# A change to a kernel

A Trainium2 kernel in Tile for eight cores. Each change is traced through the code before it is run; then its result is given, and at the end why.

## The inputs

From the reference program:

~~~python
kernel_name = 'mk_adj_ffn_d1_adj_r2_58df77'
~~~

The reference program's inputs, by name, type and shape, before any split over the cores:

~~~text
x: bfloat16 [3327, 256]
adj: bfloat16 [3327, 3327]
L0_gnn_W: bfloat16 [4, 64, 64]
L0_gnn_V: bfloat16 [4, 2, 64, 1]
L0_gnn_enc_bn_gamma: bfloat16 [256]
L0_gnn_enc_bn_beta: bfloat16 [256]
L0_gnn_enc_mlp_W: bfloat16 [256, 256]
L0_gnn_enc_mlp_b: bfloat16 [256]
L0_gnn_enc_mlp_bn_gamma: bfloat16 [256]
L0_gnn_enc_mlp_bn_beta: bfloat16 [256]
L0_gnn_dec_mlp_W: bfloat16 [256, 256]
L0_gnn_dec_mlp_b: bfloat16 [256]
L0_gnn_dec_mlp_bn_gamma: bfloat16 [256]
L0_gnn_dec_mlp_bn_beta: bfloat16 [256]
L0_ffn_Wg: bfloat16 [256, 8]
L0_ffn_bg: bfloat16 [8]
L0_ffn_W1: bfloat16 [8, 256, 1024]
L0_ffn_b1: bfloat16 [8, 1024]
L0_ffn_W2: bfloat16 [8, 1024, 256]
L0_ffn_b2: bfloat16 [8, 256]
~~~

## The kernel

This version passes the check below. Parts that the changes do not touch are left out, as marked.

~~~python
import concourse.bass as bass
import concourse.tile as tile
from concourse import mybir
dt = mybir.dt
ALU = mybir.AluOpType
AF = mybir.ActivationFunctionType
BF, F32 = dt.bfloat16, dt.float32
N, F, H = 3327, 256, 4
NT = 26
L = 416
# ... lines 11 to 16 stand in the diff
def kernel(tc, ins, outs):
    nc = tc.nc
    V, S, G, T = nc.vector, nc.scalar, nc.gpsimd, nc.tensor
    out = outs[0]
    pid = nc.partition_id()
    i0 = pid * 384
    c0 = nc.s_assert_within(3072 + 32 * pid - (pid // 4), 3072, 3295,
                            skip_runtime_bounds_check_because="pid is in range(8)")
    x, adj = ins["x"], ins["adj"]
    from contextlib import ExitStack
    es = ExitStack()
    with es:
        es.enter_context(nc.allow_low_precision(reason="bf16 intermediates"))
        cst = es.enter_context(tc.sbuf_pool(name="cst", bufs=1))
        sm = es.enter_context(tc.sbuf_pool(name="sm", bufs=1))
        big = es.enter_context(tc.sbuf_pool(name="big", bufs=1))
        W1 = big.tile([128, E, 2, FF], BF, name="W1")
# ... lines 34 to 36 left out
        W2a = big.tile([128, 4, 8, F], BF, name="W2a")
# ... lines 38 to 42 left out
        xl = cst.tile([128, 4, F], BF, name="xl")
        nc.sync.dma_start(out=xl[:, 0:3, :], in_=x[bass.ds(i0, 384), :].rearrange("(k p) f -> p k f", p=128))
        nc.sync.dma_start(out=xl[0:32, 3, :], in_=x[bass.ds(c0, 32), :])
        def load_adj(a, b):
            nc.sync.dma_start_transpose(out=P[:, a:b, 0, 0:384], in_=adj[bass.ds(i0, 384), a * 128:b * 128])
            nc.sync.dma_start_transpose(out=P[:, a:b, 0, 384:416], in_=adj[bass.ds(c0, 32), a * 128:b * 128])
# ... lines 49 to 52 left out
        for r in range(2):
            nc.scalar.dma_start(out=Vr[64 * r:64 * r + 64], in_=Vv[r].unsqueeze(0).to_broadcast([64, 2, 2, 64]))
        names = ["enc_bn_gamma", "enc_bn_beta", "enc_mlp_b", "enc_mlp_bn_gamma", "enc_mlp_bn_beta",
                 "dec_mlp_b", "dec_mlp_bn_gamma", "dec_mlp_bn_beta"]
        rows = p0p.tile([128, 128], BF, name="rows")
        We = p0p.tile([128, 2, F], BF, name="We")
        Wd = p0p.tile([128, 2, F], BF, name="Wd")
        Wg = cst.tile([128, 2, E], BF, name="Wg")
        bgb = cst.tile([128, E], BF, name="bgb")
        b2 = cst.tile([E, F], BF, name="b2")
        ident = cst.tile([128, 128], BF, name="ident")
        inv256 = p0p.tile([128, 128], BF, name="inv256")
        Wf = p00p.tile([128, 2, 8], F32, name="Wf")
        Wbd = p0p.tile([128, 2, 128], BF, name="Wbd")
        zero = p0p.tile([128, 128], BF, name="zero")
# ... lines 68 to 73 stand in the diff
        mvl = sm.tile([128, 4, 2], F32, name="mvl")
        warm = sm.tile([128, 4], F32, name="warm")
        warmb = cst.tile([128, L], BF, name="warmb")
        V.memset(warmb[:], 0.0)
        def rsqrt(dst, src_var, eps):
            V.tensor_scalar(dst, src_var, eps, None, ALU.add)
            G.tensor_tensor(dst, dst, mhalf[:, 0:dst.shape[1]], op=ALU.pow)
        with tc.psum_pool(name="acc", bufs=1) as accp:
            acc = [accp.tile([128, 512], F32, name=f"acc{c}") for c in range(2)]
            sums = accp.tile([128, 4, H], F32, name="sums")
            gram = accp.tile([128, 512], F32, name="gram")
            ps = tc.psum_pool(name="ps", bufs=2)
            psp = ps.__enter__()
            order = tc.manual_schedule(engines={nc.tensor.engine, nc.vector.engine, nc.scalar.engine})
            order.__enter__()
            G.memset(ident[:], 0.0)
            G.affine_select(out=ident[:], in_=ident[:], compare_op=ALU.not_equal, fill=1.0,
                            base=0, pattern=[[-1, 128]], channel_multiplier=1)
            G.memset(Wbd[:], 0.0)
# ... lines 93 to 96 left out
            G.memset(i256[:], 1.0 / 256)
            G.memset(mhalf[:], -0.5)
            G.memset(ones1[:], 1.0)
            V.memset(flags[:], 1.0)
            V.memset(flags[:, 4:5], 0.0)
            V.memset(rows[:], 0.0)
            V.memset(warm[:], 0.0)
            for c in range(2):
                for r in range(2):
                    q = slice(64 * r, 64 * r + 64)
                    G.tensor_copy(Wbd[q, c, r * 64:r * 64 + 64], Wn[q, c, :])
            prod = p00p.tile([128, 2, 2, 64], F32, name="prod")
            wvf = p00p.tile([128, 2, 2], F32, name="wvf")
            for w in range(2):
                V.tensor_tensor(prod[:, :, w, :], Wn[:], Vr[:, :, w, :], op=ALU.mult)
            V.reduce_sum(wvf[:], prod[:], axis=mybir.AxisListType.X)
            for r in range(2):
                for c in range(2):
                    q = slice(64 * r, 64 * r + 64)
# ... lines 116 to 118 left out
            xlT = cst.tile([128, 2, L], BF, name="xlT")
            tpl = [psp.tile([128, 512], BF, name=f"tpl{c}", tag="a") for c in range(2)]
            for c in range(2):
                for k, (l0, n) in enumerate(ITS):
                    T.transpose(tpl[c][:, l0:l0 + n], xl[:n, k, c * 128:(c + 1) * 128], ident[:n, :n])
                S.copy(xlT[:, c, :], tpl[c][:, 0:L])
# ... lines 125 to 127 left out
            for k, (l0, n) in enumerate(ITS):
                V.bn_stats(stl[:n, k, :], xl[:n, k, :])
            for k, (l0, n) in enumerate(ITS):
                V.bn_aggr(mvl[:n, k, :], stl[:n, k, :])
            rsl = sm.tile([128, 4], F32, name="rsl")
            tml = sm.tile([128, 4], F32, name="tml")
            V.tensor_scalar(tml[:], mvl[:, :, 1], 1e-5, None, ALU.add)
# ... lines 135 to 137 left out
            V.tensor_tensor(Wf[:], Wf[:], mwf[:].unsqueeze(1).to_broadcast([128, 2, 8]), op=ALU.subtract)
            V.tensor_copy(Wfc[:, 0], Wf[:])
            V.tensor_tensor(Wfc[:, 1], Wf[:], Wfc[:, 0], op=ALU.subtract)
            V.reciprocal(rsl[:], tml[:])
            fps = psp.tile([128, 4, 8], F32, name="fps", tag="b")
            for k, (l0, n) in enumerate(ITS):
                for i in range(4):
                    T.matmul(fps[:n, k, :], lhsT=xlT[:, i // 2, l0:l0 + n], rhs=Wfc[:, i % 2, i // 2, :],
                             start=(i == 0), stop=(i == 3))
            mw = psp.tile([128, F], F32, name="mw", tag="b")
            for c in range(2):
                T.matmul(mw[:, c * 128:c * 128 + 128], lhsT=inv256[:], rhs=Wbd[:, c, :], start=True, stop=True)
            fl = sm.tile([128, 2, 4, H], F32, name="fl")
# ... lines 151 to 157 left out
            with tc.collective(replica_groups=GROUPS, shared_outs=[F2[:, 0:24, :], F2c[:]], sems=1) as cc:
                (r1,) = cc.sems
                i1 = cc.remote_dma_broadcast_einops(F2[:, 0:24, :], fl[:, 1, 0:3, :], remote_sem=r1, repeat="R p k f -> S p (R k) f")
                i1 += cc.remote_dma_broadcast_einops(F2c[:], fl[0:32, 1, 3, :], remote_sem=r1, repeat="R p f -> S p R f")
                cc.wait_inc(r1, i1, acquire=[F2[:, 0:24, :], F2c[:]])
# ... lines 163 to 187 left out
            def emit_xw(k):
                l0, n = ITS[k]
# ... lines 190 to 237 left out
            with tc.collective(replica_groups=GROUPS, shared_outs=[XA[c][:, 0:24, :] for c in range(2)] +
                               [XwC[c][:] for c in range(2)], sems=1) as cc:
                (r2,) = cc.sems
                i2 = 0
                for c in range(2):
                    i2 += cc.remote_dma_broadcast_einops(XA[c][:, 0:24, :], XwL[:, c, 0:3, :], remote_sem=r2, repeat="R p k f -> S p (R k) f")
                    i2 += cc.remote_dma_broadcast_einops(XwC[c][:], XwL[0:32, c, 3, :], remote_sem=r2, repeat="R p f -> S p R f")
                cc.wait_inc(r2, i2, acquire=[XA[c][:, 0:24, :] for c in range(2)] + [XwC[c][:] for c in range(2)])
# ... lines 246 to 258 left out
            prm = cst.tile([128, 128], F32, name="prm")
# ... lines 260 to 264 left out
            Wgc = cst.tile([128, 2, 2, E], BF, name="Wgc")
# ... lines 266 to 269 left out
            eps5 = cst.tile([128, 1], F32, name="eps5")
            eps6 = cst.tile([128, 1], F32, name="eps6")
            G.memset(eps5[:], 1e-5)
            G.memset(eps6[:], 1e-6)
            def par(n, c):
                i = 2 * names.index(n) + c
                return prm[:, i:i + 1]
            def par2(n):
                i = 2 * names.index(n)
                return prm[:, i:i + 2]
            def prep0():
                V.tensor_copy(cnt[:], flags[:, bass.ds(pid, 1)])
                tp2 = psp.tile([128, 128], BF, name="tp2", tag="a")
                T.transpose(tp2[:], rows[:], ident[:])
                V.tensor_copy(prm[:], tp2[:])
                V.tensor_scalar(nb[:, 2:4], par2("dec_mlp_b"), -1.0, None, ALU.mult)
            def prep1():
                tp = psp.tile([128, 256], BF, name="tp", tag="a")
                for c in range(2):
                    T.transpose(tp[:, c * 128:(c + 1) * 128], Wbd[:, c, :], ident[:])
                V.tensor_copy(WbdT[:].rearrange("p a b -> p (a b)"), tp[:, 0:256])
            def prep2(src, dst):
                tp3 = psp.tile([128, 2, F], BF, name="tp3", tag="a")
                for a in range(2):
                    for c in range(2):
                        T.transpose(tp3[:, c, a * 128:(a + 1) * 128], src[:, a, c * 128:(c + 1) * 128], ident[:])
                V.tensor_copy(dst[:], tp3[:])
            def prep3():
                be1b = sm.tile([128, 2], BF, name="be1b")
# ... lines 299 to 304 left out
                V.tensor_tensor(benc[:], zb[:], par2("enc_mlp_b"), op=ALU.add)
                V.tensor_scalar(nb[:, 0:2], benc[:], -1.0, None, ALU.mult)
                V.tensor_scalar(cen[:], nb[:, 0:2], 0.0, None, ALU.max)
                V.tensor_scalar(zs[:], benc[:], 0.0, None, ALU.min)
                S.activation(zs[:], zs[:], AF.Exp)
            def prep4():
                V.tensor_tensor(cen[:], cen[:], zs[:], op=ALU.add)
                be2b = sm.tile([128, 2], BF, name="be2b")
                V.tensor_copy(be2b[:], par2("enc_mlp_bn_beta"))
                by = psp.tile([128, 2], F32, name="by", tag="a")
# ... lines 315 to 317 left out
            def prep5():
                mg = psp.tile([128, E], F32, name="mg", tag="a")
                for c in range(2):
                    T.matmul(mg[:], lhsT=inv256[:], rhs=Wg[:, c, :], start=(c == 0), stop=(c == 1))
                V.tensor_tensor(Wgb[:], Wg[:], mg[:].unsqueeze(1).to_broadcast([128, 2, E]), op=ALU.subtract)
                V.tensor_copy(Wgc[:, 0], Wgb[:])
                V.tensor_tensor(Wgc[:, 1], Wgb[:], Wgc[:, 0], op=ALU.subtract)
            ds, checked = {}, []
            def emit_check(t):
                d = chkp.tile([128, L], BF, name="d", bufs=4)
                V.tensor_scalar(d[:], P[:, t, 0, :], 0.0, 1.0, ALU.is_equal, ALU.subtract)
                G.tensor_tensor(d[:], d[:], P[:, t, 0, :], op=ALU.add)
                ds[t] = d
                checked.append(t)
            def emit_gram(t):
                d = ds.pop(t)
                for k, (l0, n) in enumerate(ITS):
                    T.matmul(gram[:n, l0:l0 + n], lhsT=d[:, l0:l0 + n], rhs=d[:, l0:l0 + n], start=False, stop=(t == NT - 1),
                             skip_group_check=True)
            def emit_flag():
                bad = chkp.tile([128, L], BF, name="bad")
                nbad = chkp.tile([128, 1], F32, name="nbad")
                nbadb = chkp.tile([128, 1], BF, name="nbadb")
                V.tensor_scalar(bad[:], gram[:, 0:L], 0.0, 0.0, ALU.not_equal, ALU.add, accum_out=nbad[:])
                V.tensor_copy(nbadb[:], nbad[:])
                fp = psp.tile([1, 1], F32, name="fp", tag="a")
                T.matmul(fp[:], lhsT=nbadb[:], rhs=ones1[:], start=True, stop=True)
                V.tensor_scalar(flag_i[:], fp[:], 0.0, None, ALU.not_equal)
            T.matmul(gram[:, 0:128], lhsT=zero[:], rhs=zero[:], start=True, stop=False, skip_group_check=True)
# ... lines 347 to 352 stand in the diff
            for t in range(NT):
                if 8 <= t < 24:
                    e = (t - 8) // 2
                    if t % 2 == 0:
                        G.tensor_copy(W1[0:1, e, 0, 0:1], P[0:1, t - 1, 0, 0:1])
                        nc.sync.dma_start(out=W1[:, e], in_=ins["L0_ffn_W1"][e].rearrange("(c p) f -> p c f", p=128))
                    elif e < 4:
                        G.tensor_copy(W2a[0:1, e, 0, 0:1], P[0:1, t - 1, 0, 0:1])
                        nc.sync.dma_start(out=W2a[:, e], in_=ins["L0_ffn_W2"][e].rearrange("(m p) f -> p m f", p=128))
                if t == 0:
                    emit_check(0)
                emit_mask(t)
                for _ in range(2 if t in (7, 10, 13, 16) else 1):
# ... lines 366 to 373 left out
                for tt in sorted(ds):
# ... lines 375 to 377 left out
                if t == 24:
                    flag = nc.values_load(flag_i[0:1, 0:1], min_val=0, max_val=1)
# ... lines 380 to 382 left out
            with tc.If(flag):
                with tc.sbuf_pool(name="slow", bufs=1) as sp:
# ... lines 385 to 387 left out
                    def at(tile, t):
                        return tile[:, t] if isinstance(t, int) else tile[:, bass.ds(t, 1)].squeeze(1)
                    def adj_t(t):
                        last = isinstance(t, int)
                        cols = slice(3199, 3327) if last else bass.ds(t * 128, 128)
                        nat = sp.tile([128, 4, 128], BF, name="nat")
                        nc.sync.dma_start(out=nat[:, 0:3, :], in_=adj[bass.ds(i0, 384), cols].rearrange("(k p) f -> p k f", p=128))
                        nc.sync.dma_start(out=nat[0:32, 3, :], in_=adj[bass.ds(c0, 32), cols])
                        tpa = psp.tile([128, 512], BF, name="tpa", tag="a")
                        for k, (l0, n) in enumerate(ITS):
                            T.transpose(tpa[:, l0:l0 + n], nat[:n, k, :], ident[:n, :n])
# ... lines 399 to 401 left out
                        if last:
                            V.memset(aT[0:1, :], 0.0)
                        V.tensor_scalar(pen[:], aT[:], 0.0, -3e38, ALU.is_equal, ALU.mult)
                        return aT, pen
                    def scores(t, c, aT, pen):
                        u = sp.tile([128, 2, L], F32, name="u")
                        V.tensor_tensor(u[:], F1b[:, 2 * c:2 * c + 2], at(F2, t)[:, 2 * c:2 * c + 2].unsqueeze(2).to_broadcast([128, 2, L]), op=ALU.add)
                        S.activation(u[:], u[:], AF.Tanh, scale=0.5)
                        V.tensor_scalar(u[:], u[:], 0.5, 0.5, ALU.mult, ALU.add)
                        V.tensor_tensor(u[:], u[:], aT[:].unsqueeze(1).to_broadcast([128, 2, L]), op=ALU.mult)
                        V.tensor_tensor(u[:], u[:], pen[:].unsqueeze(1).to_broadcast([128, 2, L]), op=ALU.add)
# ... lines 413 to 418 left out
                    def attend1(t):
# ... lines 420 to 423 left out
                        for c in range(2):
                            u = scores(t, c, aT, pen)
                            V.tensor_tensor(u[:], u[:], mx[:, 2 * c:2 * c + 2], op=ALU.subtract)
                            S.activation(u[:], u[:], AF.Exp)
# ... lines 428 to 432 left out
                            for r in range(2):
                                T.matmul(acc[c][64 * r:64 * r + 64, 0:L], lhsT=xa[:, 64 * r:64 * r + 64], rhs=Pt[:, r, :], start=False, stop=done,
                                         skip_group_check=True)
                                for k, (l0, n) in enumerate(ITS):
                                    T.matmul(sums[:n, k, 2 * c + r:2 * c + r + 1], lhsT=Pt[:, r, l0:l0 + n], rhs=ones1[:], start=False, stop=done,
                                             skip_group_check=True)
# ... lines 439 to 452 left out
                    T.matmul(sums[:].rearrange("p a b -> p (a b)"), lhsT=zero[:], rhs=zero[:, 0:16], start=True, stop=False,
                             skip_group_check=True)
                    for c in range(2):
                        for q in range(4):
                            T.matmul(acc[c][:, q * 128:q * 128 + 128], lhsT=zero[:], rhs=zero[:], start=(q == 0), stop=False,
                                     skip_group_check=True)
# ... lines 459 to 485 left out
        ps2 = es.enter_context(tc.psum_pool(name="ps2", bufs=1))
        order = tc.manual_schedule(engines={nc.tensor.engine, nc.vector.engine, nc.scalar.engine})
        order.__enter__()
        def keep_warm(n, tag):
            junk = ps2.tile([128, 512], F32, name="junk", tag=tag)
            for _ in range(n):
                T.matmul(junk[:, 0:L], lhsT=ident[:], rhs=warmb[:], start=True, stop=True)
        def load_table(func):
            S.activation(warm[:], warm[:], func)
# ... lines 495 to 504 left out
        def bn_exchange(st, tagn):
            al = sm.tile([128, 2, 8, 15], F32, name="al" + tagn)
            with tc.collective(replica_groups=GROUPS, shared_outs=[al[:]], sems=1) as cc:
                (recv,) = cc.sems
                inc = cc.remote_dma_broadcast_einops(al[:], st[:], remote_sem=recv, repeat="R p c f -> S p c R f")
                cc.wait_inc(recv, inc, acquire=[al[:]])
# ... lines 511 to 531 left out
        def two_banks(tag, bufs):
            return [ps2.tile([128, L], F32, name="zz", tag=tag, bufs=bufs) for _ in range(2)]
# ... lines 534 to 562 left out
        for c in range(2):
# ... lines 564 to 566 left out
            tn = ps2.tile([128, 4, 128], BF, name="tn", tag="tn", bufs=2)
# ... lines 568 to 580 left out
        with tc.collective(replica_groups=GROUPS, shared_outs=[XA[c][:, 0:24, :] for c in range(2)] + [hC[c][:] for c in range(2)], sems=3) as cc:
            s0, s1, s2 = cc.sems
            i0_ = cc.remote_dma_broadcast_einops(XAv[0][:, :, 0, :], hN[:, 0, 0, :], remote_sem=s0, repeat="R p f -> S p R f")
            i1_ = cc.remote_dma_broadcast_einops(XAv[0][:, :, 1:3, :], hN[:, 0, 1:3, :], remote_sem=s1, repeat="R p k f -> S p R k f")
            i1_ += cc.remote_dma_broadcast_einops(hC[0][:], hN[0:32, 0, 3, :], remote_sem=s1, repeat="R p f -> S p R f")
            i2_ = cc.remote_dma_broadcast_einops(XA[1][:, 0:24, :], hN[:, 1, 0:3, :], remote_sem=s2, repeat="R p k f -> S p (R k) f")
            i2_ += cc.remote_dma_broadcast_einops(hC[1][:], hN[0:32, 1, 3, :], remote_sem=s2, repeat="R p f -> S p R f")
            cc.wait_inc(s0, i0_, acquire=[XAv[0][:, :, 0, :]])
            cc.wait_inc(s1, i1_, acquire=[XAv[0][:, :, 1:3, :], hC[0][:]])
            cc.wait_inc(s2, i2_, acquire=[XA[1][:, 0:24, :], hC[1][:]])
# ... lines 591 to 593 left out
        gacc = [ps2.tile([128, 512], F32, name=f"gacc{c}", tag=f"gacc{c}") for c in range(2)]
        for c in range(2):
            for R in range(8):
                q = 32 * (R % 4)
                V.tensor_copy(XA[c][q:q + 32, 24 + R // 4, :], hC[c][:, R, :])
        def attend(c, ts, first, last):
            for t in ts:
                for r in (0, 64):
                    T.matmul(gacc[c][r:r + 64, 0:L], lhsT=XA[c][:, t, r:r + 64], rhs=P[:, t, 2 * c + r // 64, :],
                             start=(first and t == ts[0]), stop=(last and t == ts[-1]))
# ... lines 604 to 607 left out
        sm2b = sm.tile([128, 2, 2], BF, name="sm2b")
        V.tensor_copy(sm2b[:, :, 0], sm2[:])
        V.tensor_tensor(sm2b[:, :, 1], sm2[:], sm2b[:, :, 0], op=ALU.subtract)
        byp = ps2.tile([128, 2], F32, name="byp", tag="tn", bufs=2)
        byc = sm.tile([128, 3, 2], F32, name="bycs")
# ... lines 613 to 616 left out
        def norm(c):
            V.scalar_tensor_tensor(Gn[:, c, :], gacc[c][:, 0:L], sc2[:, c:c + 1], Rb[:, c, :], ALU.mult, ALU.mult)
        def heads(c):
            yps[c] = two_banks("tn", 2)
            for yp in yps[c]:
                T.matmul(yp[:], lhsT=WbdT[:, c, :], rhs=Gn[:, c, :], start=True, stop=True)
        def head_elu(c):
            ex = exps(yps[c][1][:], byc[:, 0, c:c + 1])
            rr = late.tile([128, L], F32, name="rr", tag="rr", bufs=2)
            V.tensor_scalar(rr[:], yps[c][0][:], byc[:, 1, c:c + 1], byc[:, 2, c:c + 1], ALU.max, ALU.add)
            V.scalar_tensor_tensor(Yc[:, c, :], ex[:], 1.0, rr[:], ALU.min, ALU.add)
            V.scalar_tensor_tensor(Yr[:, c, :], ex[:], 1.0, rr[:], ALU.min, ALU.add)
# ... lines 629 to 633 left out
        V.tensor_tensor(byc[:, 0, :], by0[:], byp[:], op=ALU.subtract)
        V.tensor_scalar(byc[:, 1, :], byc[:, 0, :], -1.0, None, ALU.mult)
        V.tensor_scalar(byc[:, 2, :], byc[:, 0, :], -1.0, None, ALU.add)
# ... lines 637 to 639 left out
        zz = [two_banks("mp", 4) for m in range(2)]
# ... lines 641 to 643 left out
        keep_warm(3, "gacc0")
        heads(1)
        keep_warm(6, "gacc0")
        head_elu(1)
        matvec(WdT, Yc, zz, 1)
        keep_warm(34, "gacc0")
        exx = [exps(zz[m][0][:], par("dec_mlp_b", m)) for m in range(2)]
        load_table(AF.Sqrt)
        h3 = cst.tile([128, 2, L], F32, name="h3", tag="hf", bufs=1)
        rrs = [late.tile([128, L], F32, name="rr", tag="rr", bufs=2) for c in range(2)]
        for c in range(2):
            V.scalar_tensor_tensor(rrs[c][:], zz[c][1][:], nb[:, 2 + c:3 + c], Yr[:, c, :], ALU.max, ALU.add)
        for c in range(2):
            V.scalar_tensor_tensor(h3[:, c, :], exx[c][:], 1.0, rrs[c][:], ALU.min, ALU.add)
        for c in range(2):
            bn_local(st3, h3[:, c, :], c)
        al3 = bn_exchange(st3, "3")
        sc3, mv3 = bn_coeffs(al3, "dec_mlp_bn_gamma", "3", True)
        sm3 = bn_mean(sc3, mv3, "3")
        sh3 = sm.tile([128, 2], F32, name="sh3")
# ... lines 664 to 867 stand in the diff
~~~

## The check

Each version is built for the chip and then run in the instruction-level simulator with its race detector on. The run must end, and the outputs must be finite and agree with the reference within bounds. A version can fail by a data race, a semaphore race, a deadlock, NaN or inf, wrong values, a read of memory that it has not written, or a refusal by the build. The simulator fills memory that was never written with NaN and refuses most reads of bytes that still belong to an earlier tile. Tile gives a tile its slot at its first write; tiles of one tag take their slots in the order in which the code first writes them, while other ready work may be reordered; a deadlock over slots is found when the kernel is built.

## Change 1, to the kernel above

~~~diff
--- before.py
+++ after.py
@@ -11,6 +11,7 @@
 E = 8
 FF = 1024
 GROUPS = [list(range(8))]
+CAP = 160
 ITS = [(0, 128), (128, 128), (256, 128), (384, 32)]
 def input_shard_spec():
     return {}
@@ -68,6 +69,10 @@
         i256 = cst.tile([128, 1], BF, name="i256")
         mhalf = cst.tile([128, 32], F32, name="mhalf")
         ones1 = cst.tile([128, 1], BF, name="ones1")
+        onesq = cst.tile([128, 128], BF, name="onesq")
+        tri = cst.tile([128, 128], BF, name="tri")
+        slots = cst.tile([128, CAP], BF, name="slots")
+        myslot = cst.tile([128, 2], F32, name="myslot")
         flags = cst.tile([128, 8], F32, name="flags")
         cnt = cst.tile([128, 1], F32, name="cnt")
         stl = sm.tile([128, 4, 6], F32, name="stl")
@@ -347,6 +352,13 @@
             T.matmul(gram[:, 128:256], lhsT=zero[:], rhs=zero[:], start=False, stop=False, skip_group_check=True)
             T.matmul(gram[:, 256:384], lhsT=zero[:], rhs=zero[:], start=False, stop=False, skip_group_check=True)
             T.matmul(gram[:, 384:512], lhsT=zero[:], rhs=zero[:], start=False, stop=False, skip_group_check=True)
+            G.memset(onesq[:], 1.0)
+            G.affine_select(out=tri[:], in_=onesq[:], compare_op=ALU.is_gt, fill=0.0, base=0, pattern=[[1, 128]],
+                            channel_multiplier=-1)
+            G.iota(slots[:], pattern=[[1, CAP]], base=1, channel_multiplier=0, allow_small_or_imprecise_dtypes=True)
+            G.iota(myslot[:, 0:1], pattern=[[0, 1]], base=1, channel_multiplier=1, allow_small_or_imprecise_dtypes=True)
+            for q in range(4):
+                G.tensor_scalar(myslot[32 * q:32 * q + 32, 1:2], myslot[32 * q:32 * q + 32, 0:1], 128.0 - 32 * q, None, ALU.add)
             preps = {12: prep0, 13: prep1, 14: lambda: prep2(We, WeT), 15: lambda: prep2(Wd, WdT), 16: prep3, 18: prep4, 19: prep5}
             T.matmul(sums[:].rearrange("p a b -> p (a b)"), lhsT=zero[:], rhs=zero[:, 0:16], start=True, stop=False,
                      skip_group_check=True)
@@ -664,204 +676,260 @@
         V.tensor_tensor(sh3[:], par2("dec_mlp_bn_beta"), sm3[:], op=ALU.subtract)
         Pg.__exit__(None, None, None)
         ff = es.enter_context(tc.tile_pool(name="ff", bufs=1, side="right"))
-        TG = ((0, 256, (0, 1)), (256, 160, (2, 3)))
         x2 = ff.tile([128, 2, L], F32, name="x2")
         x2h = ff.tile([128, 2, L], BF, name="x2h")
         x2l = ff.tile([128, 2, L], BF, name="x2l")
         sq = ff.tile([128, 2, L], BF, name="sq")
-        xfT = ff.tile([128, 2, L], BF, name="xfT")
-        cT = ff.tile([E, L], BF, name="cT")
-        cb = ff.tile([128, E, L], BF, name="cb")
         W2b = ff.tile([128, 4, 8, F], BF, name="W2b")
-        def prepare(g):
-            t0, tn_, ks = TG[g]
-            sl = slice(t0, t0 + tn_)
-            parts = ((slice(0, 2), 128),) if g == 0 else ((slice(0, 1), 128), (slice(1, 2), 32))
-            loc = [(j, ITS[k][0], ITS[k][1]) for j, k in enumerate(ks)]
-            for c in range(2):
-                V.scalar_tensor_tensor(x2[:, c, sl], h3[:, c, sl], sc3[:, c:c + 1], xlT[:, c, sl], ALU.mult, ALU.add)
-            yield
-            for c in range(2):
-                S.activation(sq[:, c, sl], x2[:, c, sl], AF.Square, bias=sh3[:, c:c + 1])
-                V.tensor_scalar(x2h[:, c, sl], x2[:, c, sl], sh3[:, c:c + 1], None, ALU.add)
-            yield
-            yield
-            mq = ps2.tile([128, 2, 2], F32, name="mq", tag="tn", bufs=2)
-            if g:
-                V.memset(mq[:], 1.0)
-            for i, src in enumerate((x2h, sq)):
-                for j, l0, n in loc:
-                    for c in range(2):
-                        T.matmul(mq[:n, i, j:j + 1], lhsT=src[:, c, l0:l0 + n], rhs=i256[:], start=(c == 0), stop=(c == 1))
-            yield
-            for c in range(2):
-                V.scalar_tensor_tensor(x2l[:, c, sl], x2[:, c, sl], sh3[:, c:c + 1], x2h[:, c, sl], ALU.add, ALU.subtract)
-            mean = sm.tile([128, 2], F32, name=f"mean{g}")
-            var = sm.tile([128, 2], F32, name=f"var{g}")
-            rm = sm.tile([128, 2, 2], F32, name=f"rm{g}")
-            V.tensor_copy(mean[:], mq[:, 0, :])
-            V.tensor_tensor(var[:], mean[:], mean[:], op=ALU.mult)
-            V.tensor_tensor(var[:], mq[:, 1, :], var[:], op=ALU.subtract)
-            if g == 0:
-                S.activation(rm[:, 0, :], var[:], AF.Sqrt, bias=eps5[:])
-                load_table(AF.Exp)
-            else:
-                rsqrt(rm[:, 0, :], var[:], 1e-5)
-            yield
-            lgp = ps2.tile([128, 2, E], F32, name="lgp", tag="tn", bufs=2)
-            for j, l0, n in loc:
-                for c in range(2):
-                    for i, (a, w) in enumerate(((x2h, 0), (x2h, 1), (x2l, 0))):
-                        T.matmul(lgp[:n, j, :], lhsT=a[:, c, l0:l0 + n], rhs=Wgc[:, w, c, :],
-                                 start=(c == 0 and i == 0), stop=(c == 1 and i == 2))
-            yield
-            if g == 0:
-                V.reciprocal(rm[:, 0, :], rm[:, 0, :])
-            rmh = sm.tile([128, 2, 2, 2], BF, name=f"rmh{g}")
-            V.tensor_copy(rmh[:, 0, 0], rm[:, 0])
-            V.tensor_tensor(rm[:, 1, :], rm[:, 0, :], mean[:], op=ALU.mult)
-            V.tensor_tensor(rmh[:, 1, 0], rm[:, 0], rmh[:, 0, 0], op=ALU.subtract)
-            V.tensor_copy(rmh[:, 0, 1], rm[:, 1])
-            lg = sm.tile([128, 2, E], F32, name=f"lg{g}")
-            top = sm.tile([128, 2, E], F32, name=f"top{g}")
-            comb = sm.tile([128, 2, E], F32, name=f"comb{g}")
-            msk = sm.tile([128, 2, E], F32, name=f"msk{g}")
-            if g:
-                V.memset(lg[:], 0.0)
-            for kk, n in parts:
-                nk = kk.stop - kk.start
-                V.tensor_tensor(lg[:n, kk, :], lgp[:n, kk, :], rm[:n, 0, kk].unsqueeze(2).to_broadcast([n, nk, E]), op=ALU.mult)
-            V.tensor_tensor(rmh[:, 1, 1], rm[:, 1], rmh[:, 0, 1], op=ALU.subtract)
-            for kk, n in parts:
-                nk = kk.stop - kk.start
-                V.tensor_tensor(lg[:n, kk, :], lg[:n, kk, :], bgb[:n, :].unsqueeze(1).to_broadcast([n, nk, E]), op=ALU.add)
-            yield
-            yield
-            rmt = ps2.tile([128, 2, 256], F32, name="rmt", tag=("mp", "tn")[g], bufs=(4, 2)[g])
-            rmp = [rmt[:, i, :] for i in range(2)]
-            for i in range(2):
-                for j, l0, n in loc:
-                    for w in range(2):
-                        T.matmul(rmp[i][:, l0 - t0:l0 - t0 + n], lhsT=rmh[:n, w, i, j:j + 1].to_broadcast([n, 128]), rhs=ident[:n, :n],
-                                 start=(w == 0), stop=(w == 1))
-            yield
-            xts = []
-            for c in range(2):
-                xt = ff.tile([128, 256], F32, name="xt", bufs=2)
-                V.scalar_tensor_tensor(xt[:, :tn_], x2[:, c, sl], sh3[:, c:c + 1], rmp[0][:, :tn_], ALU.add, ALU.mult)
-                V.max(out=top[:, c, :], in_=lg[:, c, :])
-                xts.append(xt)
-            V.tensor_tensor(comb[:], lg[:], top[:, :, 0:1].to_broadcast([128, 2, E]), op=ALU.subtract)
-            S.activation(comb[:], comb[:], AF.Exp)
-            yield
-            for c in range(2):
-                V.tensor_tensor(xfT[:, c, sl], xts[c][:, :tn_], rmp[1][:, :tn_], op=ALU.subtract)
-            V.tensor_tensor(msk[:], lg[:], top[:, :, 1:2].to_broadcast([128, 2, E]), op=ALU.is_ge)
-            V.tensor_tensor(comb[:], comb[:], msk[:], op=ALU.mult)
-            den = sm.tile([128, 2], F32, name=f"den{g}")
-            V.reduce_sum(den[:], comb[:], axis=mybir.AxisListType.X)
-            V.reciprocal(den[:], den[:])
-            combb = sm.tile([128, 2, E], BF, name=f"combb{g}")
-            V.tensor_tensor(combb[:], comb[:], den[:].unsqueeze(2).to_broadcast([128, 2, E]), op=ALU.mult)
-            yield
-            yield
-            yield
-            for e in range(E):
-                cbp = ps2.tile([128, 256], F32, name="cbp", tag="tn", bufs=2)
-                for j, l0, n in loc:
-                    T.matmul(cbp[:, l0 - t0:l0 - t0 + n], lhsT=combb[:n, j, e:e + 1].to_broadcast([n, 128]), rhs=ident[:n, :n],
-                             start=True, stop=True)
-                S.copy(cb[:, e, t0:t0 + tn_], cbp[:, :tn_])
-                yield
-            tn = ps2.tile([E, 256], BF, name="tn3", tag="tn", bufs=2)
-            for j, l0, n in loc:
-                T.transpose(tn[:, l0 - t0:l0 - t0 + n], combb[:n, j, :], ident[:n, :n])
-            S.copy(cT[:, t0:t0 + tn_], tn[:, :tn_])
-            yield
-        gA, gB, gO = prepare(0), prepare(1), None
-        for step in range(13):
-            next(gA)
-            if step in (6, 9):
-                keep_warm(6, "gacc0")
+        xN = ff.tile([128, 4, F], BF, name="xN")
+        x2N = ff.tile([128, 4, F], F32, name="x2N")
+        KN = ((slice(0, 3), 128), (slice(3, 4), 32))
+        mq = ps2.tile([128, 2, 4], F32, name="mq", tag="mp", bufs=4)
+        lgp = ps2.tile([128, 4, E], F32, name="lgp", tag="mp", bufs=4)
+        V.memset(mq[:], 1.0)
+        V.memset(lgp[:], 0.0)
+        for c in range(2):
+            V.scalar_tensor_tensor(x2[:, c, :], h3[:, c, :], sc3[:, c:c + 1], xlT[:, c, :], ALU.mult, ALU.add)
+        for c in range(2):
+            S.activation(sq[:, c, :], x2[:, c, :], AF.Square, bias=sh3[:, c:c + 1])
+            V.tensor_scalar(x2h[:, c, :], x2[:, c, :], sh3[:, c:c + 1], None, ALU.add)
         for e in range(4):
             G.tensor_copy(W2b[0:1, e, 0, 0:1], x2h[0:1, 1, 0:1])
             nc.sync.dma_start(out=W2b[:, e], in_=ins["L0_ffn_W2"][4 + e].rearrange("(m p) f -> p m f", p=128))
-        ob = ff.tile([128, 4, F], BF, name="ob")
-        oA = ff.tile([128, 16, F], BF, name="oA")
-        oB = ff.tile([128, 8, F], BF, name="oB")
-        oC = ff.tile([32, 8, F], BF, name="oC")
-        ys = []
-        pend, raw = [], []
+        for i, src in enumerate((x2h, sq)):
+            for k, (l0, n) in enumerate(ITS):
+                for c in range(2):
+                    T.matmul(mq[:n, i, k:k + 1], lhsT=src[:, c, l0:l0 + n], rhs=i256[:], start=(c == 0), stop=(c == 1))
+        for c in range(2):
+            V.scalar_tensor_tensor(x2l[:, c, :], x2[:, c, :], sh3[:, c:c + 1], x2h[:, c, :], ALU.add, ALU.subtract)
+        def node_major(src):
+            th = [ps2.tile([128, 2, F], BF, name="th", tag="tn", bufs=2) for _ in range(2)]
+            for k, (l0, n) in enumerate(ITS):
+                for c in range(2):
+                    T.transpose(th[k // 2][:n, k % 2, c * 128:(c + 1) * 128], src[:, c, l0:l0 + n], ident[:])
+            return th
+        th = node_major(x2h)
+        for k, (l0, n) in enumerate(ITS):
+            for c in range(2):
+                for i, (a, w) in enumerate(((x2h, 0), (x2h, 1), (x2l, 0))):
+                    T.matmul(lgp[:n, k, :], lhsT=a[:, c, l0:l0 + n], rhs=Wgc[:, w, c, :],
+                             start=(c == 0 and i == 0), stop=(c == 1 and i == 2))
+        keep_warm(6, "gacc0")
+        mean = sm.tile([128, 4], F32, name="mean")
+        var = sm.tile([128, 4], F32, name="var")
+        rs = sm.tile([128, 4], F32, name="rs")
+        V.tensor_copy(mean[:], mq[:, 0, :])
+        V.tensor_tensor(var[:], mean[:], mean[:], op=ALU.mult)
+        V.tensor_tensor(var[:], mq[:, 1, :], var[:], op=ALU.subtract)
+        S.activation(rs[:], var[:], AF.Sqrt, bias=eps5[:])
+        load_table(AF.Exp)
+        V.reciprocal(rs[:], rs[:])
+        lg = sm.tile([128, 4, E], F32, name="lg")
+        top = sm.tile([128, 4, E], F32, name="top")
+        comb = sm.tile([128, 4, E], F32, name="comb")
+        msk = sm.tile([128, 4, E], BF, name="msk")
+        posf = sm.tile([128, 4, E], F32, name="posf")
+        posb = sm.tile([128, 4, E], BF, name="posb")
+        pos4 = ff.tile([128, 4, E, 32], BF, name="pos4")
+        combb = sm.tile([128, 4, E], BF, name="combb")
+        den = sm.tile([128, 4], F32, name="den")
+        over = sm.tile([1, 2], F32, name="over")
+        over_i = sm.tile([1, 1], dt.int32, name="over_i")
+        V.tensor_tensor(lg[:], lgp[:], rs[:].unsqueeze(2).to_broadcast([128, 4, E]), op=ALU.mult)
+        V.tensor_tensor(lg[:], lg[:], bgb[:].unsqueeze(1).to_broadcast([128, 4, E]), op=ALU.add)
+        for k in range(4):
+            V.max(out=top[:, k, :], in_=lg[:, k, :])
+        V.tensor_tensor(msk[:], lg[:], top[:, :, 1:2].to_broadcast([128, 4, E]), op=ALU.is_ge)
+        pp = ps2.tile([128, 5, E], F32, name="pp", tag="mp", bufs=4)
+        V.memset(pp[:], 0.0)
+        for k, (l0, n) in enumerate(ITS):
+            for kk in range(k):
+                T.matmul(pp[:n, k, :], lhsT=onesq[:, :n], rhs=msk[:, kk, :], start=(kk == 0), stop=False)
+            T.matmul(pp[:n, k, :], lhsT=tri[:n, :n], rhs=msk[:n, k, :], start=(k == 0), stop=True)
+        for k, (l0, n) in enumerate(ITS):
+            T.matmul(pp[0:1, 4, :], lhsT=onesq[:n, 0:1], rhs=msk[:n, k, :], start=(k == 0), stop=(k == 3))
+        keep_warm(5, "gacc0")
+        for k, (l0, n) in enumerate(ITS):
+            V.tensor_scalar(xN[:n, k, :], th[k // 2][:n, k % 2, :], mean[:n, k:k + 1], rs[:n, k:k + 1], ALU.subtract, ALU.mult)
+        V.scalar_tensor_tensor(posf[:], pp[:, 0:4, :], 1.0, msk[:], ALU.add, ALU.mult)
+        St, Gt, hs, Yg, gs = {}, {}, {}, {}, {}
+        def one_hot(e):
+            St[e] = ff.tile([128, 4, CAP], BF, name="St", bufs=6)
+            for k, (l0, n) in enumerate(ITS):
+                V.tensor_scalar(St[e][:n, k, :], slots[:n, :], posf[:n, k, e:e + 1], None, ALU.is_equal)
+        def gather(e):
+            xg = ps2.tile([128, 2, CAP], F32, name="xg", tag="mp", bufs=4)
+            for c in range(2):
+                for k, (l0, n) in enumerate(ITS):
+                    T.matmul(xg[:, c, :], lhsT=xN[:n, k, c * 128:(c + 1) * 128], rhs=St[e][:n, k, :], start=(k == 0), stop=(k == 3))
+            xs = ff.tile([128, 2, CAP], BF, name="xs", bufs=2)
+            S.copy(xs[:], xg[:])
+            return xs
+        def back(i, rows, col):
+            pb = ps2.tile([128, L], F32, name="pb", tag="mp", bufs=4)
+            for k, (l0, n) in enumerate(ITS):
+                T.matmul(pb[:, l0:l0 + n], lhsT=rows(k, n), rhs=ident[:n, :n], start=True, stop=True)
+            Gt[i] = ff.tile([128, L], BF, name="Gt", bufs=3)
+            V.tensor_scalar(Gt[i][:], pb[:], myslot[:, col:col + 1], None, ALU.is_equal)
+        def gates(i, parts):
+            Yg[i] = ps2.tile([128, 264], F32, name="Yg", tag="tn", bufs=2)
+            for q, e, s0, s1 in parts:
+                for k, (l0, n) in enumerate(ITS):
+                    T.matmul(Yg[i][q:q + s1 - s0, 256:257], lhsT=St[e][:n, k, s0:s1], rhs=combb[:n, k, e:e + 1],
+                             start=(k == 0), stop=(k == 3))
+            gs[i] = ff.tile([128, 1], F32, name="gs", bufs=3)
+            V.tensor_copy(gs[i][:], Yg[i][:, 256:257])
+        Ys, yb = {}, []
+        def leave(i):
+            Ys[i] = ff.tile([128, F], BF, name="Ys", bufs=2)
+            S.mul(Ys[i][:], Yg[i][:, 0:F], gs[i][:, 0:1])
+        def scatter(i, first, last):
+            if first:
+                yb.extend(ps2.tile([128, 2, F], F32, name=f"y{j}", tag=f"gacc{j}") for j in range(2))
+            for k, (l0, n) in enumerate(ITS):
+                T.matmul(yb[k // 2][:n, k % 2, :], lhsT=Gt[i][:, l0:l0 + n], rhs=Ys[i][:], start=(first and k % 2 == 0), stop=last,
+                         skip_group_check=True)
+        def W2(e):
+            return (W2a if e < 4 else W2b)[:, e % 4]
+        one_hot(0)
+        xs = gather(0)
+        V.tensor_tensor(comb[:], lg[:], top[:, :, 0:1].to_broadcast([128, 4, E]), op=ALU.subtract)
+        S.activation(comb[:], comb[:], AF.Exp)
+        V.tensor_copy(posb[:], posf[:])
+        def gate_values():
+            V.tensor_tensor(comb[:], comb[:], msk[:], op=ALU.mult)
+            V.reduce_sum(den[:], comb[:], axis=mybir.AxisListType.X)
+            V.reciprocal(den[:], den[:])
+            V.tensor_tensor(combb[:], comb[:], den[:].unsqueeze(2).to_broadcast([128, 4, E]), op=ALU.mult)
+        cT = ff.tile([E, L], BF, name="cT")
+        pend = []
         def down(item):
-            g, e, m, hT = item
-            tn_ = TG[g][1]
-            for c in range(2):
-                T.matmul(ys[g][:, c, :tn_], lhsT=(W2a if e < 4 else W2b)[:, e % 4, m, c * 128:(c + 1) * 128], rhs=hT[:, :tn_],
-                         start=(e == 0 and m == 0 and c == 0), stop=(e == 7 and m == 7), skip_group_check=True)
-        def emit_out(g):
-            t0, tn_, ks = TG[g]
-            y = ys[g]
-            oT = ff.tile([128, 2, 256], BF, name="oT", bufs=2)
-            for c in range(2):
-                V.scalar_tensor_tensor(oT[:, c, :tn_], x2[:, c, t0:t0 + tn_], sh3[:, c:c + 1], y[:, c, :tn_], ALU.add, ALU.add)
-                yield
-            for j, k in enumerate(ks):
-                l0, n = ITS[k]
-                tnp = ps2.tile([128, F], BF, name="tno", tag="tn", bufs=2)
+            e, m = item
+            T.matmul(Yg[e][:, 0:F], lhsT=hs[e][:, m, 0:128], rhs=W2(e)[:, m, :], start=(m == 0), stop=(m == 7))
+            if m == 7:
+                leave(e)
+                if e % 4 == 3:
+                    R = e // 4
+                    gates(8 + R, [(32 * j, 4 * R + j, 128, CAP) for j in range(4)])
+                    for mm in range(8):
+                        for j in range(4):
+                            T.matmul(Yg[8 + R][32 * j:32 * j + 32, 0:F], lhsT=hs[4 * R + j][:, mm, 128:CAP], rhs=W2(4 * R + j)[:, mm, :],
+                                     start=(mm == 0), stop=(mm == 7))
+                    leave(8 + R)
+        flag2 = None
+        for e in range(E):
+            hs[e] = ff.tile([128, 8, CAP], BF, name="hs", bufs=5)
+            for m in range(8):
+                u = ps2.tile([128, CAP], F32, name="u", tag="mp", bufs=4)
                 for c in range(2):
-                    T.transpose(tnp[:n, c * 128:(c + 1) * 128], oT[:, c, l0 - t0:l0 - t0 + n], ident[:])
-                (S.copy if j else V.tensor_copy)(ob[:n, k, :], tnp[:n, :])
-                yield
-            if g == 0:
-                with tc.collective(replica_groups=GROUPS, shared_outs=[oA[:]], sems=1) as cc:
-                    inc1 = cc.remote_dma_broadcast_einops(oA[:], ob[:, 0:2, :], remote_sem=cc.sems[0], repeat="R p k f -> S p (R k) f")
-                    cc.wait_inc(cc.sems[0], inc1, acquire=[oA[:]])
-                nc.sync.dma_start(out=out[0:3072, :].rearrange("(r k p) f -> k p r f", k=3, p=128)[0], in_=oA[:, 0:16:2, :])
-                nc.sync.dma_start(out=out[0:3072, :].rearrange("(r k p) f -> k p r f", k=3, p=128)[1], in_=oA[:, 1:16:2, :])
-            else:
-                with tc.collective(replica_groups=GROUPS, shared_outs=[oB[:], oC[:]], sems=1) as cc:
-                    inc1 = cc.remote_dma_broadcast_einops(oB[:], ob[:, 2, :], remote_sem=cc.sems[0], repeat="R p f -> S p R f")
-                    inc1 += cc.remote_dma_broadcast_einops(oC[:], ob[0:32, 3, :], remote_sem=cc.sems[0], repeat="R p f -> S p R f")
-                    cc.wait_inc(cc.sems[0], inc1, acquire=[oB[:], oC[:]])
-                nc.sync.dma_start(out=out[0:3072, :].rearrange("(r k p) f -> k p r f", k=3, p=128)[2], in_=oB[:])
-                nc.scalar.dma_start(out=out[3072:3200, :].rearrange("(r p) f -> p r f", p=32), in_=oC[:, 0:4, :])
-                nc.scalar.dma_start(out=out[3200:3231, :], in_=oC[1:32, 4, :])
-                nc.scalar.dma_start(out=out[3231:3327, :].rearrange("(r p) f -> p r f", p=32), in_=oC[:, 5:8, :])
-        for g, (t0, tn_, ks) in enumerate(TG):
-            y = ps2.tile([128, 2, 256], F32, name=f"y{g}", tag=f"gacc{g}")
-            ys.append(y)
-            gO = emit_out(0)
-            for i in range(64):
-                e, m = i // 8, i % 8
-                up_ = ps2.tile([128, 256], F32, name="up_", tag="mp", bufs=4)
-                for c in range(2):
-                    T.matmul(up_[:, :tn_], lhsT=W1[:, e, c, m * 128:(m + 1) * 128], rhs=xfT[:, c, t0:t0 + tn_], start=(c == 0), stop=(c == 1))
-                b1c = prm[:, 64 + i:65 + i]
-                hr = ff.tile([128, 256], BF, name="hr", bufs=6)
-                if i % 4 == 3 and (g or i >= 32):
-                    V.tensor_scalar(hr[:, :tn_], up_[:, :tn_], b1c, 0.0, ALU.add, ALU.max)
+                    T.matmul(u[:], lhsT=W1[:, e, c, m * 128:(m + 1) * 128], rhs=xs[:, c, :], start=(c == 0), stop=(c == 1))
+                b1c = prm[:, 64 + 8 * e + m:65 + 8 * e + m]
+                if m % 3 == 2:
+                    V.tensor_scalar(hs[e][:, m, :], u[:], b1c, 0.0, ALU.add, ALU.max)
                 else:
-                    S.activation(hr[:, :tn_], up_[:, :tn_], AF.Relu, bias=b1c)
-                raw.append((e, m, hr))
-                if g == 0 and (i in (2, 3) or (i % 4 == 1 and i > 4)):
-                    next(gA, None)
-                while raw and (g or i > 1):
-                    e_, m_, h_ = raw.pop(0)
-                    hT = ff.tile([128, 256], BF, name="hT", bufs=8)
-                    V.tensor_tensor(hT[:, :tn_], h_[:, :tn_], cb[:, e_, t0:t0 + tn_], op=ALU.mult)
-                    pend.append((g, e_, m_, hT))
-                if len(pend) > 5:
+                    S.activation(hs[e][:, m, :], u[:], AF.Relu, bias=b1c)
+                pend.append((e, m))
+                if m == 0:
+                    if e == 0:
+                        gate_values()
+                    if e < 7:
+                        one_hot(e + 1)
+                if m == 1:
+                    back(e, lambda k, n: posb[:n, k, e:e + 1].to_broadcast([n, 128]), 0)
+                if m == 2:
+                    gates(e, [(0, e, 0, 128)])
+                if m == 4 and e < 7:
+                    nxt = gather(e + 1)
+                if m == 5 and e > 0:
+                    scatter(e - 1, e == 1, False)
+                if m == 6 and e == 4:
+                    scatter(8, False, False)
+                if e == 2 and m == 3:
+                    V.tensor_copy(pos4[:], posb[:].unsqueeze(3).to_broadcast([128, 4, E, 32]))
+                if e in (3, 6) and m == 6:
+                    R = e // 4
+                    back(8 + R, lambda k, n: pos4[:n, k, 4 * R:4 * R + 4, :].rearrange("p a b -> p (a b)"), 1)
+                if len(pend) > 3:
                     down(pend.pop(0))
-                if g == 0 and i >= 8 and i % 5 in (0, 3):
-                    next(gB, None)
-                if g == 1 and i >= 8 and i % 3 == 2:
-                    next(gO, None)
-                if i == 60:
+                if e == 5 and m == 3:
+                    flag2 = nc.values_load(over_i[0:1, 0:1], min_val=0, max_val=1)
+                if e == 5 and m == 7:
+                    tc_ = ps2.tile([E, L], BF, name="tc", tag="mp", bufs=4)
+                    for k, (l0, n) in enumerate(ITS):
+                        T.transpose(tc_[:, l0:l0 + n], combb[:n, k, :], ident[:n, :n])
+                    S.copy(cT[:], tc_[:])
+                if e == 6 and m == 3:
+                    for k, (l0, n) in enumerate(ITS):
+                        T.matmul(yb[k // 2][:n, k % 2, :], lhsT=cT[:, l0:l0 + n], rhs=b2[:], start=False, stop=False, skip_group_check=True)
+                if e == 0 and m == 3:
+                    for k, (l0, n) in enumerate(ITS):
+                        S.copy(x2N[:n, k, :], th[k // 2][:n, k % 2, :])
+                if e == 1 and m in (2, 4, 6, 7):
+                    k = (2, 4, 6, 7).index(m)
+                    l0, n = ITS[k]
+                    tl = ps2.tile([128, F], BF, name="tl", tag="mp", bufs=4)
                     for c in range(2):
-                        T.matmul(y[:, c, :tn_], lhsT=b2[:, c * 128:(c + 1) * 128], rhs=cT[:, t0:t0 + tn_], start=False, stop=False,
-                                 skip_group_check=True)
+                        T.transpose(tl[:n, c * 128:(c + 1) * 128], x2l[:, c, l0:l0 + n], ident[:])
+                    V.tensor_tensor(x2N[:n, k, :], x2N[:n, k, :], tl[:n, :], op=ALU.add)
+                if e == 1 and m == 1:
+                    V.reduce_max(over[:, 0:1], pp[0:1, 4, :], axis=mybir.AxisListType.X)
+                    V.tensor_scalar(over_i[:], over[:, 0:1], CAP + 0.5, None, ALU.is_gt)
+            if e < 7:
+                xs = nxt
         while pend:
             down(pend.pop(0))
-        for _ in emit_out(1):
-            pass
+        scatter(7, False, False)
+        scatter(9, False, True)
         order.__exit__(None, None, None)
+        with tc.If(flag2):
+            xfT = ff.tile([128, 2, L], BF, name="xfT")
+            hd = ff.tile([128, 8, L], BF, name="hd")
+            ya = ff.tile([128, 4, F], F32, name="ya")
+            for c in range(2):
+                tx = ps2.tile([128, L], BF, name="tx", tag="tn", bufs=2)
+                for k, (l0, n) in enumerate(ITS):
+                    T.transpose(tx[:, l0:l0 + n], xN[:n, k, c * 128:(c + 1) * 128], ident[:n, :n])
+                V.tensor_copy(xfT[:, c, :], tx[:])
+            for k, (l0, n) in enumerate(ITS):
+                yd = ps2.tile([128, F], F32, name="yd", tag="tn", bufs=2)
+                T.matmul(yd[:n, :], lhsT=cT[:, l0:l0 + n], rhs=b2[:], start=True, stop=True)
+                V.tensor_copy(ya[:n, k, :], yd[:n, :])
+            w1e = ff.tile([128, 2, FF], BF, name="w1e")
+            w2e = ff.tile([128, 8, F], BF, name="w2e")
+            b1e = ff.tile([128, 8], F32, name="b1e")
+            ce = ff.tile([128, 4], F32, name="ce")
+            for half in range(2):
+                with tc.For_i(0, 4, 1) as ei:
+                    V.tensor_copy(w1e[:].unsqueeze(1), W1[:, bass.ds(ei + 4 * half, 1)])
+                    V.tensor_copy(w2e[:].unsqueeze(1), (W2b if half else W2a)[:, bass.ds(ei, 1)])
+                    V.tensor_copy(b1e[:], prm[:, bass.ds(64 + 32 * half + ei * 8, 8)])
+                    for kk, n in KN:
+                        V.tensor_copy(ce[:n, kk].unsqueeze(2), combb[:n, kk, bass.ds(ei + 4 * half, 1)])
+                    for m in range(8):
+                        u = ps2.tile([128, L], F32, name="ud", tag="mp", bufs=4)
+                        for c in range(2):
+                            T.matmul(u[:], lhsT=w1e[:, c, m * 128:(m + 1) * 128], rhs=xfT[:, c, :], start=(c == 0), stop=(c == 1))
+                        S.activation(hd[:, m, :], u[:], AF.Relu, bias=b1e[:, m:m + 1])
+                    for k, (l0, n) in enumerate(ITS):
+                        yd = ps2.tile([128, F], F32, name="yd", tag="tn", bufs=2)
+                        for m in range(8):
+                            T.matmul(yd[:n, :], lhsT=hd[:, m, l0:l0 + n], rhs=w2e[:, m, :], start=(m == 0), stop=(m == 7))
+                        V.scalar_tensor_tensor(ya[:n, k, :], yd[:n, :], ce[:n, k:k + 1], ya[:n, k, :], ALU.mult, ALU.add)
+            for k, (l0, n) in enumerate(ITS):
+                V.tensor_copy(yb[k // 2][:n, k % 2, :], ya[:n, k, :])
+        ob = ff.tile([128, 4, F], BF, name="ob")
+        oA = [ff.tile([128, 8, F], BF, name=f"oA{k}") for k in range(3)]
+        oC = ff.tile([32, 8, F], BF, name="oC")
+        for k, (l0, n) in enumerate(ITS):
+            V.tensor_tensor(ob[:n, k, :], yb[k // 2][:n, k % 2, :], x2N[:n, k, :], op=ALU.add)
+        with tc.collective(replica_groups=GROUPS, shared_outs=[o[:] for o in oA] + [oC[:]], sems=3) as cc:
+            inc = [cc.remote_dma_broadcast_einops(oA[k][:], ob[:, k, :], remote_sem=cc.sems[k], repeat="R p f -> S p R f") for k in range(3)]
+            inc[2] += cc.remote_dma_broadcast_einops(oC[:], ob[0:32, 3, :], remote_sem=cc.sems[2], repeat="R p f -> S p R f")
+            for k in range(3):
+                cc.wait_inc(cc.sems[k], inc[k], acquire=[oA[k][:]] + ([oC[:]] if k == 2 else []))
+        ov = out[0:3072, :].rearrange("(r k p) f -> k p r f", k=3, p=128)
+        for k in range(3):
+            nc.sync.dma_start(out=ov[k], in_=oA[k][:])
+        nc.scalar.dma_start(out=out[3072:3200, :].rearrange("(r p) f -> p r f", p=32), in_=oC[:, 0:4, :])
+        nc.scalar.dma_start(out=out[3200:3231, :], in_=oC[1:32, 4, :])
+        nc.scalar.dma_start(out=out[3231:3327, :].rearrange("(r p) f -> p r f", p=32), in_=oC[:, 5:8, :])
~~~

### Trace

1. Hunks in order.
- Constants: `CAP = 160`.
- `cst` tiles: `onesq`, `tri`, `slots`, `myslot` are declared.
- Pool-engine setup: memset, `affine_select`, two `iota`s and four adds fill those four tiles.
- Tail: the two-group `prepare`/`down`/`emit_out` code goes. New `ff` tiles (`xN`, `x2N`, `St`, `hs`, `Gt`, `Ys`, `pos4` and others) come. PSUM is used through tags `mp` (4 bufs), `tn` (2 bufs), `gacc0` and `gacc1`. Per-expert gather, FFN and scatter follow, then an `If(flag2)` fallback, and one output collective with three semaphores.

2. Setup. `tri` keeps 1 where column − partition > 0, so `lhsT=tri` counts earlier nodes strictly. `slots` runs 1..160 in every partition, and bf16 holds these integers exactly. `myslot[:,0]` is p+1. Column 1 is p+1+128−32q, so each 32-partition quadrant holds 129..160. Each of the four adds reads the partitions of its own quadrant, but the cores that do so also wrote those partitions in the `iota`. All four tiles are written in full before the tail reads them.

3. PSUM budget. `tn` 2 + `mp` 4 + `gacc0` 1 + `gacc1` 1 makes 8 banks. The largest tile is `yb` at 2×256×4 = 2048 bytes, one bank. `Yg` is 264×4 = 1056 bytes. No growth in banks.

4. `mq` and `lgp`. Are unwritten rows read? `V.memset(mq[:], 1.0)` and `V.memset(lgp[:], 0.0)` cover rows 32..127 of column 3. There var is 1 − 1 = 0, and eps5 keeps the root positive. The groups run one after another, each starting with `start=True`, so a cleared bit never hits an open group. `pp` is treated alike. Finite values result.

5. `node_major(x2h)`. It creates two `th` tiles: `ps2.tile([128, 2, F], BF, name="th", tag="tn", bufs=2)`. For k=0,1 the transposes write `th[0]`; for k=2,3 they write `th[1]`. So both `tn` slots hold `th` tiles. The readers are the `xN` normalisation on VectorE and, much later, `S.copy(x2N[:n, k, :], th[k // 2][:n, k % 2, :])`, printed under `if e == 0 and m == 3`. Neither slot can be released before those copies.

6. Question: does any tile of tag `tn` get its first write before the copies? The code up to the expert loop uses `mp` (`pp`, `xg`) and `gacc0` (`keep_warm`). In the loop `gates` does `Yg[i] = ps2.tile([128, 264], F32, name="Yg", tag="tn", bufs=2)` and writes it by matmul. It is called at `if m == 2: gates(e, [(0, e, 0, 128)])`. For e=0 that is trip m=2, one trip before the copies. The suspicion stands and needs the engine orders.

7. Hand run of e=0, under `order = tc.manual_schedule(engines={nc.tensor.engine, nc.vector.engine, nc.scalar.engine})`, which remains open until `order.__exit__` after the loop and fixes these three engines to the written order.
- m=0: TensorE `u`; ScalarE Relu; `gate_values`; `one_hot(1)`.
- m=1: TensorE `u`; ScalarE Relu; `back(0)`, whose `pb` is in `mp`.
- m=2: TensorE `u`; VectorE Relu (2 % 3 == 2); then TensorE `gates(0)`: four matmuls into `Yg[0]`, which needs a `tn` slot.
- m=3: TensorE `u`, two matmuls; ScalarE Relu of that `u` (3 % 3 == 0); `down((0,0))`; then ScalarE's four copies from `th`.

8. The waits, followed around.
- `gates(0)` on TensorE waits for a `tn` slot, hence for the release of `th[0]` or `th[1]`.
- Release of `th[0]` needs ScalarE's copies for k=0,1; of `th[1]`, those for k=2,3.
- Those copies stand behind ScalarE's `S.activation(hs[e][:, m, :], u[:], AF.Relu, bias=b1c)` for m=3.
- That activation reads the m=3 `u`, written by TensorE matmuls that stand behind `gates(0)` in TensorE's order.
The cycle is closed: TensorE → `th` release → ScalarE → TensorE. No data timing opens it.

9. Could a slot be spare? Earlier `tn` tiles such as `byp` and the `heads` banks only take slots; the tag has two. Both `th` tiles are first written before `Yg[0]` in code, and tiles of one tag take slots in that order. Both have their last reader at m=3. There is no third slot.

10. Does `mp` hide a similar problem? `pp` is still read at e=1, m=1 by `V.reduce_max(over[:, 0:1], pp[0:1, 4, :]...)`, so it holds one of four `mp` slots through e=0. `mq`, `lgp` and `xg` are read early and free theirs. With slots drawn from a free pool, three remain for `u` and `pb`, which suffices. The `tn` cycle does not depend on this.

11. Later `tn` trips, had the start worked. `down` lags by three, so `(0,7)` pops at e=1, m=2, after `gates(1)`: `Yg[0]` and `Yg[1]` share two slots. At e=4, m=2, `Yg[4]` is created, then `leave(3)` frees `Yg[3]`, and `gates(8)` takes that slot. `St` at that moment holds indices 0..5, six of six; `hs` holds 0..4, five of five. These fit, so only the first trip is short.

12. Operand rules. `ob` adds one PSUM input (`yb`) to one SBUF input (`x2N`). `posf` takes `pp` from PSUM and `msk` from SBUF. `tl` likewise pairs with SBUF. GpSimd work added touches only SBUF. Transposes write bf16 in even runs, as the Trainium skill's PSUM page requires for elements to land at their own addresses. In `gates`, column 256 is finished before `down` opens columns 0:256 in the same bank, so the cleared bits harm nothing.

13. Space. `ff` loses `cb`, `hr`, `hT` and `oB`, among others, and gains `St` (7680 bytes), `hs` (12800) and new fallback tiles, among others. The other pools stand partly in lines left out, so the total cannot be formed.

14. Output. Three semaphores carry three increments, the `oC` increment joining `sems[2]`, with `oC` acquired on that wait. The three row blocks plus the class rows cover 0..3327. No fault shows there.

15. Weighing. The certain fault is the slot cycle on `tn` at e=0, m=2 against the copies at m=3. It is met when the build schedules the kernel, ahead of any simulated value. A space refusal is the only rival, and it cannot be shown from the printed lines. The forecast is that the build will report a deadlock over slots.

Verdict before the run: it deadlocks (chance of passing: 6 in 100).

### Result

The version deadlocked.

~~~text
concourse.bass_interp.DeadlockException: Deadlock detected!
Tile Yg_2360 (needed by I-2361, InstMatmult from kernel.py::778) is waiting for a slot of tag 'tn' of pool 'ps2' (bufs=2); all of that tag's slots are held by th_2216, th_2217.
If the tiles on a line above must be live at the same time, raise bufs= for their tag or give some of them another tag.
Core 0, ins I-2362, InstMatmult from kernel.py::778 deadlocked waiting for instruction I-2361, InstMatmult from kernel.py::778 to start in instruction I-2362
Core 0, ins I-2363, InstMatmult from kernel.py::778 deadlocked waiting for instruction I-2362, InstMatmult from kernel.py::778 to start in instruction I-2363
Core 0, ins I-2366, InstTensorCopy from kernel.py::781 deadlocked waiting for instruction I-2364, InstMatmult from kernel.py::778 to complete in instruction I-2366
Core 0, ins I-2368, InstMatmult from kernel.py::825 deadlocked waiting for instruction I-2364, InstMatmult from kernel.py::778 to start in instruction I-2368
Core 0, ins I-2369, InstMatmult from kernel.py::825 deadlocked waiting for instruction I-2368, InstMatmult from kernel.py::825 to start in instruction I-2369
Core 0, ins I-2370, InstActivation from kernel.py::830 deadlocked waiting for instruction I-2369, InstMatmult from kernel.py::825 to complete in instruction I-2370
Core 0, ins I-2371, InstMatmult from kernel.py::808 deadlocked waiting for instruction I-2366, InstTensorCopy from kernel.py::781 to complete in instruction I-2371
Core 0, ins I-2371, InstMatmult from kernel.py::808 deadlocked waiting for instruction I-2369, InstMatmult from kernel.py::825 to start in instruction I-2371
Core 0, ins I-2372, InstTensorCopy from kernel.py::866 deadlocked waiting for instruction I-2370, InstActivati
~~~

## Trying a fix

Step 8 found this cycle. `Yg_2360` at line 778 is `Yg[0]` in `gates(0)`; `th_2216` and `th_2217` are the two `th` tiles; line 866 is their `S.copy`, behind activation I-2370 and matmul I-2369. The message is cut. The copies must precede `gates(0)`, so they move to m=1.

~~~diff
--- before.py
+++ after.py
@@ -862,5 +862,5 @@
                     for k, (l0, n) in enumerate(ITS):
                         T.matmul(yb[k // 2][:n, k % 2, :], lhsT=cT[:, l0:l0 + n], rhs=b2[:], start=False, stop=False, skip_group_check=True)
-                if e == 0 and m == 3:
+                if e == 0 and m == 1:
                     for k, (l0, n) in enumerate(ITS):
                         S.copy(x2N[:n, k, :], th[k // 2][:n, k % 2, :])
~~~

At m=1 the four ScalarE copies stand behind work that needs only matmuls issued before `gates(0)`, so both `th` tiles free their slots. Recounting later trips gives at most two `Yg`, two `Ys`, three `Gt`, six `St` and five `hs` live, within their bufs, and `pp` leaves three `mp` slots. The patch adds no storage. The risk is a second fault in the long new tail, such as numeric error or the unseen fallback, which the deadlock hid. Chance of passing: 80 in 100.

The patched version passed the check.

The pass confirms that the `tn` cycle is gone and that nothing it hid fails this check; the patched version was not run on a chip. Its one hunk cures the fault, adds no tile and keeps the whole change. It gives up only the later place of four ScalarE copies, now ahead of the Relu for m=3. Placing them at m=0 would also do by the same reasoning. "The copies must precede `gates(0)`" is too strict: by the engine orders, they need only precede ScalarE's Relu for m=3, so a place after `gates(0)` at m=2, where the Relu runs on VectorE, closes no cycle either. Neither place was run. "The unseen fallback" is wrong too: the code under `tc.If(flag2)` is printed. Whether the inputs of the check enter it is not shown, so the pass may say nothing of its values.

## Why change 1 failed

A slot of tag `tn` is taken at a tile's first write and kept until its last reader. `tc.manual_schedule` keeps ScalarE and TensorE in written order, so when no slot is spare, a last reader may not stand behind work that depends on the write that needs its slot, or on anything queued after that write on the same engine. Both rules come from the stated rules of Tile and the trace. Before the change, `prepare` read each `tn` tile before it needed that slot again.

On a chip. The build stops while the instructions are being ordered, so no program exists and nothing reaches a chip.

The trace in hindsight. Step 8 decided it, on the order run by hand in step 7; the run of the patched version agrees.

Step 2 is false: "the cores that do so also wrote those partitions in the `iota`". Cores are counted from the operand's start partition, so for q = 1 core 0 adds on partitions 32 to 47, which core 2 wrote in the `iota` starting at 0. Only q = 0 matches. The patched version keeps those lines and passes the check, race detector included; whether a wait orders the cores on a chip is not shown.

The first result settles step 9: no third `tn` slot was free. The counts of step 11 fit the pass. Step 13 rested on left-out lines and formed no total; the pass shows that the build found room.

To carry over. When a change keeps PSUM tiles alive for a late copy under a fixed engine order, check whether a new tile of the same tag with no spare slot is first written before that copy, and whether the copying engine must first pass work that depends on that write or on what is queued behind it on the writing engine.
